# A change to a kernel

A Trainium2 kernel in raw Bass. Each change is traced through the code before it is run; then its result is given, and at the end why.

## The inputs

From the reference program:

~~~python
kernel_name = 'mk_decoder_postln_d1_seqx_r4_3ec612'
~~~

The reference program's inputs, by name, type and shape:

~~~text
x: float32 [8, 256, 256]
ctx_1024: float32 [8, 256, 256]
L0_attn_w_qkv: float32 [256, 768]
L0_attn_b_qkv: float32 [768]
L0_attn_w_proj: float32 [256, 256]
L0_attn_b_proj: float32 [256]
L0_xattn_Wq: float32 [256, 256]
L0_xattn_Wk: float32 [256, 256]
L0_xattn_Wv: float32 [256, 256]
L0_xattn_gru_wih: float32 [768, 256]
L0_xattn_gru_whh: float32 [768, 256]
L0_xattn_gru_bih: float32 [768]
L0_xattn_gru_bhh: float32 [768]
L0_xattn_slot_norm_w: float32 [256]
L0_xattn_input_norm_w: float32 [256]
L0_ffn_expert_sel: float32 [16, 256]
L0_ffn_keys: float32 [16, 256, 64]
L0_ffn_values: float32 [16, 64, 256]
L0_ffn_route_scale: float32 [1]
~~~

## The kernel

This version passes the check below. Parts that the changes do not touch are left out, as marked.

~~~python
from contextlib import ExitStack
import concourse.bass as bass
from concourse import mybir
F32, F32R, BF16 = mybir.dt.float32, mybir.dt.float32r, mybir.dt.bfloat16
ALU = mybir.AluOpType
ACT = mybir.ActivationFunctionType
AX = mybir.AxisListType
B, T, D = 8, 256, 256
P = 128
H, DH = 16, 16
NT = T // P
NC = D // P
G3 = 3 * D
NE, EH, TOPK = 16, 64, 4
NH = NE * EH // P
ITERS = 3
PAIRS = B // 2
LN_EPS, RMS_EPS = 1e-5, 1e-6
MASKED = -1e30
HI, LO = 0, 1
# ... lines 21 to 24 left out
LEAD = 4
TAIL = 8
K_ROWS = 2 * 3 * DH
# ... lines 28 to 34 left out
def after(engine, signal, count):
    if count > 0:
        engine.wait_ge(signal, count)
def decoder_layer(nc, x, xT, ctx, w_qkv, w_proj, wq, wk, wv, wihT, whhT, eselT, keys, values, cols, lines, out):
    stack = ExitStack()
    with stack:
        def sb(name, shape, dt=F32, where=stack):
            return where.enter_context(nc.sbuf_tensor(name, shape, dt))
        def sem(name):
            return stack.enter_context(nc.semaphore(name))
        events = []
        passed = sem("passed")
        def event(name, per, step=1):
            events.append((sem(name), per * step))
            return events[-1][0]
        ident = sb("ident", [P, P])
# ... lines 51 to 56 left out
        qk_w_hl = sb("qk_w_hl", [P, 2, NC, D], F32R)
        v_w_hl = sb("v_w_hl", [P, 2, NC, G3], F32R)
        whhT_hl = sb("whhT_hl", [P, 2, NC, G3], F32R)
        eselT_hl = sb("eselT_hl", [P, 2, NC, NE], F32R)
        cols_sb = sb("cols_sb", [P, 21])
        lines_sb = sb("lines_sb", [P, 2, D])
        bq_col, bih_col, bhh_col = cols_sb[:, 0:4], cols_sb[:, 4:10], cols_sb[:, 10:16]
        slot_col, input_col, route_col = cols_sb[:, 16:18], cols_sb[:, 18:20], cols_sb[:, 20:21]
        bv_row, bp_row = lines_sb[:, 0, :], lines_sb[:, 1, :]
        brz_col = sb("brz_col", [P, 4])
        x1T = sb("x1T", [P, NC, B * T])
        s1 = ExitStack()
        sa = ExitStack()
        wqkv_hl = sb("wqkv_hl", [P, 2, 3, NC, D], F32R, where=sa)
        xT_in = sb("xT_in", [P, NC, 2 * T], where=sa)
        xT_hl = sb("xT_hl", [P, 2, NC, 2 * T], F32R, where=sa)
        q_hl = sb("q_hl", [P, 2, 2, NC, T], F32R, where=sa)
        k_hl = sb("k_hl", [P, 2, 2, NC, T], F32R, where=sa)
# ... lines 75 to 91 left out
        q_op = sb("q_op", [K_ROWS + 1, 2, 2, H // 2, T], F32R, where=sq_op)
# ... lines 93 to 106 left out
        k_op = sb("k_op", [K_ROWS + 1, 2, H // 2, T], F32R, where=s1)
# ... lines 108 to 117 left out
        st_wq = sb("st_wq", [P, NC, D], where=s0)
        st_wk = sb("st_wk", [P, NC, D], where=s0)
        st_wv = sb("st_wv", [P, NC, D], where=s0)
        st_ihT = sb("st_ihT", [P, NC, G3], where=s0)
        st_hhT = sb("st_hhT", [P, NC, G3], where=s0)
        st_esel = sb("st_esel", [P, NC, NE], where=s0)
# ... lines 124 to 153 left out
        gate = sb("gate", [P, NT, NE])
        gsum = sb("gsum", [P, NT])
# ... lines 156 to 161 stand in the diff
        s_inv = sb("s_inv", [P, 2, NT], where=s2)
        tot = sb("tot", [P, T], where=s2)
# ... lines 164 to 170 left out
        bank = [stack.enter_context(nc.psum_tensor(f"bank{n}", [P, 512], F32)) for n in range(8)]
        def halves(b):
            return bank[b][:, :].rearrange("p (a n) -> p a n", a=2)
        w_in = [sem(f"w_in{n}") for n in range(9)]
        consts = sem("consts")
        prep_mm = sem("prep_mm")
        prep_act = sem("prep_act")
        prep_pool = sem("prep_pool")
        prep_dve = sem("prep_dve")
        ffn_in, ffn_hi, ffn_lo = sem("ffn_in"), sem("ffn_hi"), sem("ffn_lo")
        x_arr = [sem(f"x_arr{j}") for j in range(2)]
        xT_arr, xT_hi, xT_lo = sem("xT_arr"), sem("xT_hi"), sem("xT_lo")
        xr_ok = sem("xr_ok")
# ... lines 184 to 189 stand in the diff
        neg_mm, neg_ok = sem("neg_mm"), sem("neg_ok")
        neg_in = [sem(f"neg_in{h}") for h in range(2)]
        t_mm, exp_ok, sel_ok, pv_mm = sem("t_mm"), sem("exp_ok"), sem("sel_ok"), sem("pv_mm")
        a_ok, yT_mm, inv_ok, yn_ok = sem("a_ok"), sem("yT_mm"), sem("inv_ok"), sem("yn_ok")
        y_mm, y_hi, y_lo = sem("y_mm"), sem("y_hi"), sem("y_lo")
        pr_mm, u1_ok = sem("pr_mm"), sem("u1_ok")
        ln1, var1, rstd1, x1_ok = sem("ln1"), sem("var1"), sem("rstd1"), sem("x1_ok")
        x1T_mm, x1T_ok = sem("x1T_mm"), sem("x1T_ok")
# ... lines 198 to 223 left out
        cross_chain, expert_chain = sem("cross_chain"), sem("expert_chain")
# ... lines 225 to 228 left out
        BESIDE = {(0, 0): [("neg", 4, 1), ("k", 2, 2)], (0, 1): [("k", 2, 3)], (1, 1): [("yT", 2, -1)],
                  (2, 0): [("neg", 4, 2), ("v", 2, 2)], (2, 1): [("y", 2, -1)],
                  (3, 0): [("x1T", 2, -2)], (3, 1): [("pr", 2, -1)],
# ... lines 232 to 238 stand in the diff
            work = []
            for name, per, first in BESIDE.get((place, third), ()):
                low, high = BOUNDS[name]
                if low <= per * period + first < high:
# ... lines 243 to 246 left out
        for quad in QUADS_AND_TAIL:
            for third in range(3):
                for name, n in beside(quad, third):
                    turn += turn % 2 == 0 and (name, n) == ("x1T", B - 1)
                    for part in range(2 if name == "yT" else 1):
                        b = 6 + turn % 2
                        BESIDE_BANK[name, n, part], BESIDE_FREE[name, n, part] = b, freed[b]
                        freed[b] = {"neg": (neg_ok, n + 1), "k": (k_lo, n + 1), "q": (q_lo, n + 1), "v": (v_ok, n + 1),
# ... lines 255 to 260 stand in the diff
            return jobs + [(("vg", 3 * j + g), vg[g], vg_lo, 6, 6 + 3 * j + g + 1) for g in range(3)]
        def front(u):
# ... lines 263 to 301 left out
        def bank_free(jobs, i, key, final=False):
            at = [job[0] for job in jobs].index(key)
# ... lines 304 to 308 left out
        def split3(pe, dst, left, right, first, last):
            for n, (a, b) in enumerate(PASSES):
                mm = pe.matmul(dst, left(a), right(b), start=first and n == 0, stop=last and n == 2,
                               skip_group_check=True)
            return mm
# ... lines 314 to 319 left out
        def f32(ap):
            return ap.bitcast(F32)
        block = stack.enter_context(nc.Block())
        @block.sync
        def _(sp):
            def rows(w, n):
                return w.rearrange("(c p) n -> p c n", p=P)
# ... lines 327 to 329 left out
            def load_xT(pair):
                after(sp, xT_lo, 2 * pair)
                sp.dma_start(xT_in[:, :, :], rows(xT[pair, :, :], NC)).then_inc(xT_arr, 16)
            def rows_of(mem, n):
                return mem[n, :, :, :].rearrange("s (a d) w -> s d a w", a=3)
            def write_q(pair, b):
                sp.wait_ge(q_lo, 2 * pair + 2)
                dst = rows_of(q_rows, 2 * pair + b)
                hi = f32(q_hl[:, HI, b, :, :]).rearrange("p c t -> p (c t)")
                for part in range(2):
                    sp.dma_start(dst[:, :, part, :], hi).then_inc(rows_out[b], 16)
                sp.dma_start(dst[:, :, 2, :], f32(q_hl[:, LO, b, :, :]).rearrange("p c t -> p (c t)")).then_inc(rows_out[b], 16)
            def write_k(pair, b):
                sp.wait_ge(k_lo, 2 * pair + 2)
                dst = rows_of(k_rows, 2 * pair + b)
                hi = f32(k_hl[:, HI, b, :, :]).rearrange("p c t -> p (c t)")
                for part in range(0, 3, 2):
# ... lines 347 to 353 stand in the diff
                    sp.dma_start(f32(q_op[48 * e:48 * e + 48, n % 2, e, pairs, :]).rearrange("p q t -> p (q t)"),
                                 q_rows[n, :, :, :].rearrange("(s e) r w -> e r s w", e=2)[e, :, 2 * half:2 * half + 2, :]
                                 ).then_inc(ops_in[n % 2][half], 16)
                sp.dma_start(f32(k_op[0:K_ROWS, n % 2, pairs, :]).rearrange("p q t -> p (q t)"),
                             k_rows[n, :, :, :].rearrange("(s e) r w -> (e r) s w", e=2)[:, 2 * half:2 * half + 2, :]
                             ).then_inc(ops_in[n % 2][half], 16)
            def maxima(hh):
                n, half = hh // 2, hh % 2
                sp.wait_ge(neg_ok, hh + 1)
                for e in range(2):
                    sp.dma_start(f32(q_op[K_ROWS:K_ROWS + 1, n % 2, e, 4 * half:4 * half + 4, :]),
# ... lines 365 to 372 stand in the diff
            sp.dma_start(lines_sb[:, :, :], lines.rearrange("p (a n) -> p a n", a=2)).then_inc(w_in[4], 16)
            sp.dma_start(st_wv[:, :, :], rows(wv, NC)).then_inc(w_in[6], 16)
            sp.dma_start(st_ihT[:, :, :], rows(wihT, NC)).then_inc(w_in[6], 16)
# ... lines 376 to 388 stand in the diff
            for quad in QUADS_AND_TAIL:
                period, place = divmod(quad, 8)
                if 0 <= quad < QUADS - 8:
                    for signal, count in events[quad::QUADS - 8]:
                        sp.sem_inc(signal, count)
                if quad == QUADS - 10:
# ... lines 395 to 401 stand in the diff
                    if 2 <= 2 * period < B:
                        load_x(2 * period)
                elif place == 1 and 1 <= period + 1 < PAIRS:
                    write_k(period + 1, 0)
# ... lines 406 to 408 left out
                elif place == 3 and 1 <= period + 1 < PAIRS:
                    write_k(period + 1, 1)
                elif place == 4:
                    if 2 <= 2 * period + 2 < B:
                        operands(2 * period + 2, 1)
# ... lines 414 to 421 stand in the diff
                if quad % 2 == 0 and 0 <= quad // 2 + 1 < 2 * B:
                    maxima(quad // 2 + 1)
# ... lines 424 to 431 left out
            sp.dma_start(st_keys[:, :, :], rows(keys, NC)).then_inc(ffn_in, 16)
            sp.dma_start(st_values[:, :, :], rows(values, NH)).then_inc(ffn_in, 16)
# ... lines 434 to 440 left out
            for j in range(2):
                sp.wait_ge(stored[j], 16 * (PAIRS + 1))
        @block.gpsimd
        def _(pool):
            pool.memset(mean_col[:, :], 1.0 / D).then_inc(consts, 1)
            pool.memset(ident[:, :], 0.0).then_inc(consts, 1)
            pool.memset(mask32[:, :], 0.0).then_inc(consts, 1)
            pool.wait_ge(consts, 3)
            pool.affine_select(out=ident[:, :], in_=ident[:, :], compare_op=ALU.not_equal, fill=1.0,
                               base=0, pattern=[[-1, P]], channel_multiplier=1).then_inc(consts, 1)
            pool.affine_select(out=mask32[:, :], in_=mask32[:, :], compare_op=ALU.is_ge, fill=MASKED,
                               base=0, pattern=[[-1, P]], channel_multiplier=1).then_inc(consts, 1)
            pool.wait_ge(consts, 5)
            pool.tensor_copy(ident16[:, :], ident[:, :]).then_inc(consts, 1)
# ... lines 455 to 471 stand in the diff
            def text_lo(piece):
                pool.wait_ge(xT_hi, piece + 1)
                pool.tensor_tensor(xT_hl[:, LO, piece % 2, :], xT_in[:, piece % 2, :], f32(xT_hl[:, HI, piece % 2, :]),
                                   ALU.subtract).then_inc(xT_lo, 1)
# ... lines 476 to 480 left out
            def causal(tile, quad, third):
                pool.wait_ge(exp_ok, 3 * quad + third + 1)
# ... lines 483 to 491 left out
            def next_slots_lo(i, j):
                pool.wait_ge(sl_hi, due(UNITS, i, UNITS + j + 1))
                pool.tensor_tensor(slots_hl[:, j, LO, :, :], x1T[:, :, bass.ds((i + 1) * (2 * T) + j * T, T)],
                                   f32(slots_hl[:, j, HI, :, :]), ALU.subtract).then_inc(sl_lo, 1)
# ... lines 496 to 499 left out
            def first_context(quad):
# ... lines 501 to 505 left out
                    next_slots_lo(-1, 1)
                elif quad == QUADS + 2:
# ... lines 508 to 514 stand in the diff
                period, place = divmod(quad, 8)
                if place == 5 and 1 <= period + 2 < PAIRS:
                    text_lo(2 * (period + 2))
# ... lines 518 to 531 left out
                first_context(quad)
            pool.wait_ge(x1T_ok, B)
# ... lines 534 to 545 stand in the diff
                    j = u % 2
                    pool.wait_ge(at_hi, due(UNITS, i, u + 1))
                    pool.tensor_tensor(attn_hl[:, j, LO, :, :], attn[:, j, :, :],
                                                    f32(attn_hl[:, j, HI, :, :]), ALU.subtract).then_inc(at_lo, 1)
                for u in range(UNITS):
# ... lines 551 to 560 left out
                    if last and u < 4:
                        part, staged = ((keys_hl, st_keys), (values_hl, st_values))[u // 2]
                        half = slice(u % 2 * (NC if u < 2 else NH) // 2, (u % 2 + 1) * (NC if u < 2 else NH) // 2)
# ... lines 564 to 575 left out
            def experts(i, first=False):
                for j in range(2):
                    for g in range(4):
                        n = 4 * j + g
                        pool.wait_ge(h_hi, due(8, i, n + 1))
                        pool.tensor_tensor(hid_hl[:, j, LO, 2 * g:2 * g + 2, :], hid[:, g, :, :],
                                           f32(hid_hl[:, j, HI, 2 * g:2 * g + 2, :]), ALU.subtract).then_inc(h_lo, 1)
# ... lines 583 to 590 left out
        def _(act):
            def copy(dst, src, **kw):
                return act.activation(dst, src, ACT.Copy, **kw)
            act.wait_ge(consts, 1)
# ... lines 595 to 613 stand in the diff
                copy(negT[:, hh % 2, :], bank[BESIDE_BANK["neg", hh, 0]][0:8, 0:T]).then_inc(neg_ok, 1)
            def exps(quad, third):
                act.wait_ge(t_mm, 3 * quad + third + 1)
                after(act, pv_mm, quad - 2)
# ... lines 618 to 620 left out
            def heads_out(n, half):
                act.wait_ge(pv_mm, 4 * n + 2 * half + 2)
                after(act, yT_mm, 2 * n)
                copy(a_sb[:, half, :], bank[4 + half][:, :]).then_inc(a_ok, 1)
# ... lines 625 to 668 left out
            def scale(i, u):
                act.wait_ge(rb_mm, due(UNITS, i, u + 1))
                copy(rs_bc[:, u % 2, :], bank[1][:, 0:T]).then_inc(rb_ok, 1)
# ... lines 672 to 678 left out
            def attn_hi(i, u):
                j = u % 2
                act.wait_ge(at_ok, due(UNITS, i, u + 1))
                copy(attn_hl[:, j, HI, :, :], attn[:, j, :, :]).then_inc(at_hi, 1)
# ... lines 683 to 689 stand in the diff
                elif quad == QUADS - 4:
                    context_text_hi(-1, 0, True)
                    copy(slots_hl[:, 0, HI, :, :], next_text(-1, 0)).then_inc(sl_hi, 1)
# ... lines 693 to 699 left out
                elif quad == QUADS:
                    context_values_hi(-1, 0, 2, True)
                    context_text_hi(-1, 1, True)
                    copy(slots_hl[:, 1, HI, :, :], next_text(-1, 1)).then_inc(sl_hi, 1)
# ... lines 704 to 711 left out
                elif quad == QUADS + 4:
                    scale(-1, UNITS)
                    soft(-1, UNITS)
                elif quad == QUADS + 7:
# ... lines 716 to 746 stand in the diff
                    act.wait_ge(prep_pool, 1)
                for third in range(3):
                    key = place, third
                    if place % 2 == 0 and third == 1 and 0 <= quad // 2 + 1 < 2 * B:
# ... lines 751 to 787 left out
            def cross(i, last=False):
# ... lines 789 to 812 left out
                for u in range(UNITS):
# ... lines 814 to 826 left out
                        context_squares(i, 1)
                    if last and u < 4:
# ... lines 829 to 835 stand in the diff
                    if u + 1 < UNITS:
                        attn_hi(i, u + 1)
# ... lines 838 to 916 left out
        def _(dve):
            def sub_hi(dst, src, hi):
                return dve.tensor_tensor(dst, src, f32(hi), ALU.subtract)
            prep = [0]
            def step(ins):
                ins.then_inc(prep_dve, 1)
                prep[0] += 1
                dve.wait_ge(prep_dve, prep[0])
# ... lines 925 to 930 stand in the diff
                                         ALU.add, ALU.subtract).then_inc(lo, 1)
            def queries_lo(n, b):
                operand_lo(n, q_hl, bq_col[:, n % 2:n % 2 + 1], q_hi, q_lo, b)
            def keys_lo(n, b):
                operand_lo(n, k_hl, bq_col[:, NC + n % 2:NC + n % 2 + 1], k_hi, k_lo, b)
            def values_out(n, b):
                dve.wait_ge(v_mm, n + 1)
                after(dve, pv_mm, 4 * (n - 2))
                for t in range(NT):
                    r = dve.tensor_tensor(v_aug[:, n % 3, t, :, 0:DH], halves(b)[:, t, :].rearrange("p (h d) -> p h d", d=DH),
                                          bv_row[:, :].rearrange("p (h d) -> p h d", d=DH), ALU.add)
                r.then_inc(v_ok, 1)
            def maxima(quad, third):
                hh, s2 = quad // 2, quad % 2
                fill = 3 * quad + third
# ... lines 946 to 974 left out
                dve.tensor_tensor(u1[:, n % 2, :, :], halves(BESIDE_BANK["pr", n, 0]), x_in[:, n % 2, :, :], ALU.add).then_inc(u1_ok, 1)
# ... lines 976 to 999 left out
            def context_keys_lo(r, j, first=False):
                dve.wait_ge(kT_hi, due(2, r, 2 + j + 1))
                src = halves(context_bank(("kT", j), first))
                for c in range(NC):
                    ins = dve.scalar_tensor_tensor(kT_hl[:, j, LO, c, :], src[:, c, :], slot_col[:, c:c + 1],
                                                   f32(kT_hl[:, j, HI, c, :]), ALU.mult, ALU.subtract)
                ins.then_inc(kT_lo, 1)
            def context_values_lo(r, j, g, first=False):
                dve.wait_ge(vg_hi, due(6, r, 6 + 3 * j + g + 1))
                src = halves(context_bank(("vg", 3 * j + g), first))
                for row, size, t in VG_ROWS[g]:
                    rows = slice(2 * g + row, 2 * g + row + size)
                    ins = dve.scalar_tensor_tensor(vg_hl[:, j, LO, rows, :], src[:, row:row + size, :], c_rs[:, j, t:t + 1],
# ... lines 1013 to 1052 left out
            def first_context(quad):
# ... lines 1054 to 1077 left out
                    soft(-1, UNITS)
                elif quad == QUADS + 5:
                    soft_sum(-1, UNITS)
# ... lines 1081 to 1125 stand in the diff
                        keys_lo(2 * period + 2, BESIDE_BANK["k", 2 * period + 2, 0])
                    elif key == (0, 2) and 2 <= 2 * period + 3 < B:
                        keys_lo(2 * period + 3, BESIDE_BANK["k", 2 * period + 3, 0])
                    elif key == (1, 0) and 0 <= 2 * period - 2 < B:
# ... lines 1130 to 1135 left out
                    elif key == (2, 1) and 1 <= 2 * period + 2 < B:
                        values_out(2 * period + 2, BESIDE_BANK["v", 2 * period + 2, 0])
                    elif key == (2, 2) and 0 <= 2 * period - 1 < B:
                        heads_lo(2 * period - 1)
                    elif key == (3, 2) and 0 <= 2 * period - 1 < B:
# ... lines 1141 to 1147 stand in the diff
                    elif key == (5, 2) and 0 <= 2 * period < B:
                        inverse_sums(2 * period)
                        heads(2 * period, 0)
                    elif key == (6, 0) and 0 <= 2 * period < B:
# ... lines 1152 to 1354 left out
        def _(pe):
            def project(b, n, pair, which):
                for c in range(NC):
                    mm = split3(pe, bank[b][:, :], lambda a: wqkv_hl[:, a, which, c, n * P:(n + 1) * P],
                                lambda a: xT_hl[:, a, c, :], c == 0, c == 1)
                return mm
            def values_of(b, n):
                j = n % 2
                for t in range(NT):
                    at = j * T + t * P
                    for c in range(NC):
                        mm = split3(pe, halves(b)[:, t, :], lambda a: xT_hl[:, a, c, at:at + P],
                                    lambda a: wqkv_hl[:, a, 2, c, :], c == 0, c == 1)
                mm.then_inc(v_mm, 1)
# ... lines 1369 to 1376 stand in the diff
                        for e in range(2):
                            pe.matmul(bank[b][:, (2 * c + e) * P:(2 * c + e + 1) * P], q_op[0:K_ROWS, n % 2, e, pair_of(quad, c), 0:P],
                                      k_op[0:K_ROWS, n % 2, pair_of(quad, c), 0:P], start=c + e == 0, stop=False, skip_group_check=True)
                    mm = pe.matmul(bank[b][:, :].rearrange("p (h n) -> p h n", h=4), ident16[:, :], mask16[:, :, :],
# ... lines 1381 to 1388 left out
            def turned(quad, third):
                n, fill = quad // 4, 3 * quad + third
# ... lines 1391 to 1533 left out
            def first_context(quad):
# ... lines 1535 to 1558 left out
                elif quad == QUADS + 4:
                    scales(-1, UNITS, True)
# ... lines 1561 to 1596 stand in the diff
                        heads(quad - 1)
                    for name, n in beside(quad, third):
# ... lines 1599 to 1624 left out
            def cross(i, last=False):
# ... lines 1626 to 1650 left out
                for u in range(UNITS):
# ... lines 1652 to 1658 left out
                        context_text(i, 0)
                    if u + 1 < UNITS:
# ... lines 1661 to 1667 stand in the diff
                            transpose4(pe, FIRST_TEXT[j], lambda t, c: x2[:, j * NT + t, c * P:(c + 1) * P]).then_inc(tT_mm, 1)
                    if u == 4 and not last:
# ... lines 1670 to 1778 left out
~~~

## The check

Each version is built for the chip and then run in the instruction-level simulator with its race detector on. The run must end, and the outputs must be finite and agree with the reference within bounds. A version can fail by a data race, a semaphore race, a deadlock, NaN or inf, wrong values, a read of memory that it has not written, or a refusal by the build. The simulator fills memory that was never written with NaN and refuses most reads of bytes that still belong to an earlier tile.

## Change 1, to the kernel above

~~~diff
--- before.py
+++ after.py
@@ -156,6 +156,10 @@
         ginv = sb("ginv", [P, NT])
         gateT_hl = sb("gateT_hl", [P, 2, T], F32R)
         spread = sb("spread", [P, NH, P], F32R)
+        sp0 = ExitStack()
+        spot = sb("spot", [P, 6, K_ROWS], F32R, where=sp0)
+        spot_col = sb("spot_col", [P, 2, DH], where=sp0)
+        sp0.close()
         s2 = ExitStack()
         s_max = sb("s_max", [P, 2, NT], where=s2)
         s_sum = sb("s_sum", [P, 2, NT], where=s2)
@@ -184,6 +188,9 @@
         q_mm, q_hi, q_lo = sem("q_mm"), sem("q_hi"), sem("q_lo")
         k_mm, k_hi, k_lo = sem("k_mm"), sem("k_hi"), sem("k_lo")
         v_mm, v_ok = sem("v_mm"), sem("v_ok")
+        xT_first = [sem(f"xT_first{b}") for b in range(2)]
+        spot_in, spot_ok = sem("spot_in"), sem("spot_ok")
+        set_mm, set_q, set_k = sem("set_mm"), sem("set_q"), sem("set_k")
         rows_out = [sem(f"rows_out{b}") for b in range(2)]
         ops_in = [[sem(f"ops_in{b}{h}") for h in range(2)] for b in range(2)]
         n_mm, max_ok = sem("n_mm"), sem("max_ok")
@@ -232,7 +239,7 @@
                   (4, 0): [("neg", 4, 3), ("v", 2, 3)], (5, 1): [("yT", 2, 0)],
                   (6, 0): [("neg", 4, 4), ("q", 2, 4)], (6, 1): [("y", 2, 0)],
                   (7, 0): [("x1T", 2, -1), ("q", 2, 5)], (7, 1): [("pr", 2, 0)]}
-        BOUNDS = {"neg": (0, 16), "k": (2, 8), "q": (2, 8), "v": (1, 8), "yT": (0, 8), "y": (0, 8), "pr": (0, 8), "x1T": (0, 8)}
+        BOUNDS = {"neg": (0, 16), "k": (2, 8), "q": (2, 8), "v": (2, 8), "yT": (0, 8), "y": (0, 8), "pr": (0, 8), "x1T": (0, 8)}
         QUADS_AND_TAIL = range(-LEAD, QUADS + TAIL)
         def beside(quad, third):
             period, place = divmod(quad, 8)
@@ -255,6 +262,8 @@
                                     "yT": (yn_ok, 2 * n + part + 1), "y": (y_lo, n + 1), "pr": (u1_ok, n + 1),
                                     "x1T": (x1T_ok, n + 1)}[name]
                         turn += 1
+        def set_bank(n, use):
+            return 2 + (3 * n + use) % 4
         def context(j):
             cT, kT, *vg = ((0, 1, 3, 2, 0), (1, 0, 3, 6, 7))[j]
             jobs = [(("cT", j), cT, cT_lo, 2, 2 + j + 1), (("kT", j), kT, kT_lo, 2, 2 + j + 1)]
@@ -347,7 +356,7 @@
                     sp.dma_start(dst[:, :, part, :], hi).then_inc(rows_out[b], 16)
                 sp.dma_start(dst[:, :, 1, :], f32(k_hl[:, LO, b, :, :]).rearrange("p c t -> p (c t)")).then_inc(rows_out[b], 16)
             def operands(n, half):
-                sp.wait_ge(rows_out[n % 2], 16 * 6 * (n // 2 + 1))
+                sp.wait_ge(rows_out[n % 2], 16 * 6 * (n // 2))
                 after(sp, t_mm, 3 * (4 * (n - 2) + 2 * half + 2))
                 pairs = slice(4 * half, 4 * half + 4)
                 for e in range(2):
@@ -365,8 +374,9 @@
                                  f32(negT[4 * e:4 * e + 4, hh % 2, :])).then_inc(neg_in[hh % 2], 16)
             sp.dma_start(cols_sb[:, :], cols).then_inc(w_in[0], 16)
             sp.dma_start(st_qkv[:, 0, :, :], rows(w_qkv[0, :, :], NC)).then_inc(w_in[1], 16)
-            load_xT(0)
+            sp.dma_start(xT_in[:, :, 0:T], rows(xT[0, :, :], NC)[:, :, 0:T]).then_inc(xT_first[0], 16)
             sp.dma_start(st_qkv[:, 1, :, :], rows(w_qkv[1, :, :], NC)).then_inc(w_in[2], 16)
+            sp.dma_start(xT_in[:, :, T:], rows(xT[0, :, :], NC)[:, :, T:]).then_inc(xT_first[1], 16)
             sp.dma_start(st_qkv[:, 2, :, :], rows(w_qkv[2, :, :], NC)).then_inc(w_in[3], 16)
             sp.dma_start(st_wk[:, :, :], rows(wk, NC)).then_inc(w_in[5], 16)
             sp.dma_start(st_wq[:, :, :], rows(wq, NC)).then_inc(w_in[5], 16)
@@ -376,13 +386,6 @@
             sp.dma_start(st_hhT[:, :, :], rows(whhT, NC)).then_inc(w_in[7], 16)
             sp.dma_start(st_proj[:, :, :], rows(w_proj, NC)).then_inc(w_in[8], 16)
             sp.dma_start(st_esel[:, :, :], rows(eselT, NC)).then_inc(w_in[8], 16)
-            write_q(0, 0)
-            write_k(0, 0)
-            sp.wait_ge(consts, 15)
-            operands(0, 0)
-            operands(0, 1)
-            write_q(0, 1)
-            write_k(0, 1)
             load_xT(1)
             load_x(0)
             load_x(1)
@@ -395,7 +398,7 @@
                     for j in range(2):
                         sp.dma_start(c_in[:, j, :, :], ctx[j, :, :].rearrange("(t p) d -> p t d", p=P)).then_inc(c_arr[j], 16)
                 if place == 0:
-                    if 1 <= 2 * period + 1 < B:
+                    if 3 <= 2 * period + 1 < B:
                         operands(2 * period + 1, 1)
                     if 1 <= period + 1 < PAIRS:
                         write_q(period + 1, 0)
@@ -414,8 +417,7 @@
                     if 2 <= 2 * period + 1 < B:
                         load_x(2 * period + 1)
                 elif place == 6:
-                    if 1 <= 2 * period + 3 < B:
-                        after(sp, consts, 17 if period == -1 else 0)
+                    if 3 <= 2 * period + 3 < B:
                         operands(2 * period + 3, 0)
                     if 2 <= period + 3 < PAIRS:
                         load_xT(period + 3)
@@ -455,17 +457,26 @@
             for e in range(4):
                 pool.tensor_copy(mask16[:, e, :], mask32[:, :]).then_inc(consts, 1)
             pool.memset(half_neg[:, :], -0.5).then_inc(consts, 1)
+            pool.memset(f32(spot[:, :, :]), 0.0).then_inc(consts, 1)
+            pool.wait_ge(consts, 12)
+            pool.wait_ge(spot_in, 1)
+            def rows_of_part(kind, e, part):
+                at = 3 * DH * e + DH * part
+                pool.tensor_copy(spot[:, kind, at:at + DH], spot_col[:, e, :]).then_inc(spot_ok, 1)
             for e in range(2):
-                pool.memset(f32(q_op[:, 0, e, :, :]), 0.0).then_inc(consts, 1)
-            pool.wait_ge(consts, 13)
+                for part in range(2):
+                    rows_of_part(e, e, part)
+                rows_of_part(2 + e, e, 2)
+                for part in range(0, 3, 2):
+                    rows_of_part(4, e, part)
+                rows_of_part(5, e, 1)
+            pool.wait_ge(spot_ok, 12)
             for batch in range(2):
                 pool.memset(f32(k_op[K_ROWS:K_ROWS + 1, batch, :, :]), 1.0).then_inc(consts, 1)
-            pool.wait_ge(consts, 15)
-            for e in range(2):
-                pool.memset(f32(q_op[:, 1, e, :, :]), 0.0).then_inc(consts, 1)
+            pool.wait_ge(consts, 14)
             for batch in range(3):
                 pool.memset(v_aug[:, batch, :, :, :], 1.0).then_inc(consts, 1)
-            pool.wait_ge(consts, 20)
+            pool.wait_ge(consts, 17)
             def rstd(i, var, ev, std, k, slot):
                 pool.wait_ge(var, due(2, i, k))
                 pool.tensor_tensor(std[:, 1, :], std[:, 0, :], half_neg[:, :], ALU.pow).then_inc(ev, 1)
@@ -508,7 +519,7 @@
                     slot_norm(-1, UNITS)
                 elif quad == QUADS + 4:
                     slot_norm(-1, UNITS + 1)
-            pool.wait_ge(prep_act, 7)
+            pool.wait_ge(prep_act, 5)
             pool.tensor_tensor(wproj_hl[:, LO, :, :], st_proj[:, :, :], f32(wproj_hl[:, HI, :, :]), ALU.subtract).then_inc(prep_pool, 1)
             pool.wait_ge(w_in[4], 16)
             for quad in QUADS_AND_TAIL:
@@ -534,12 +545,12 @@
             pool.memset(spread32[:, :, :], 0.0).then_inc(consts, 1)
             pool.memset(f32(gateT_hl[:, :, :]), 0.0).then_inc(consts, 1)
             pool.memset(prb[:, :, NE:], -1.0).then_inc(consts, 1)
-            pool.wait_ge(consts, 23)
+            pool.wait_ge(consts, 20)
             for n, off in enumerate((0, 32)):
                 rows = spread32[off:off + 32, :, :].rearrange("p c (e m) -> p (c e) m", e=2)
                 pool.affine_select(out=rows, in_=rows, compare_op=ALU.not_equal, fill=1.0, base=0,
                                    pattern=[[-1, NE], [0, EH]], channel_multiplier=1).then_inc(consts, 1)
-            pool.wait_ge(consts, 25)
+            pool.wait_ge(consts, 22)
             pool.tensor_copy(spread[:, :, :], spread32[:, :, :]).then_inc(consts, 1)
             def cross(i, last=False):
                 def attn_lo(u):
@@ -595,19 +606,34 @@
             copy(warm[:, :], mean_col[:, :])
             def text_hi(piece):
                 pair, c = divmod(piece, 2)
-                act.wait_ge(xT_arr, 16 * (pair + 1))
+                act.wait_ge(xT_arr, 16 * pair)
                 after(act, v_mm, 2 * pair)
                 copy(xT_hl[:, HI, c, :], xT_in[:, c, :]).then_inc(xT_hi, 1)
             def operand_hi(n, mm, hl, bias, hi, b):
                 pair, c = divmod(n, 2)
                 act.wait_ge(mm, n + 1)
+                if pair == 1:
+                    act.wait_ge(set_mm, 24)
                 for batch in range(2):
-                    after(act, rows_out[batch], 16 * 6 * pair)
+                    after(act, rows_out[batch], 16 * 6 * (pair - 1))
                 act.activation(hl[:, HI, :, c, :], halves(b), ACT.Identity, bias=bias).then_inc(hi, 1)
             def queries_hi(n, b):
                 operand_hi(n, q_mm, q_hl, bq_col[:, n % 2:n % 2 + 1], q_hi, b)
             def keys_hi(n, b):
                 operand_hi(n, k_mm, k_hl, bq_col[:, NC + n % 2:NC + n % 2 + 1], k_hi, b)
+            def first_text_hi(batch):
+                act.wait_ge(xT_first[batch], 16)
+                copy(xT_hl[:, HI, :, batch * T:(batch + 1) * T], xT_in[:, :, batch * T:(batch + 1) * T]).then_inc(xT_hi, 1)
+            def first_operand_hi(batch, mm, hl, bias, hi, b):
+                act.wait_ge(mm, batch + 1)
+                for c in range(NC):
+                    r = act.activation(hl[:, HI, batch, c, :], halves(b)[:, c, :], ACT.Identity, bias=bias[:, c:c + 1])
+                r.then_inc(hi, 1)
+            def set_queries(n):
+                batch, s = divmod(n, 4)
+                for e in range(2):
+                    act.wait_ge(set_mm, 3 * n + e + 1)
+                    copy(q_op[0:K_ROWS, batch, e, 2 * s:2 * s + 2, :], halves(set_bank(n, e))[0:K_ROWS, :, :]).then_inc(set_q, 1)
             def maxima_out(hh):
                 act.wait_ge(neg_mm, hh + 1)
                 after(act, neg_in[hh % 2], 32 * (hh // 2))
@@ -683,7 +709,7 @@
             def first_context(quad):
                 if quad == QUADS - 7:
                     for batch in range(2):
-                        act.wait_ge(rows_out[batch], 16 * 6 * PAIRS)
+                        act.wait_ge(rows_out[batch], 16 * 6 * (PAIRS - 1))
                     context_squares(-1, 0)
                 elif quad == QUADS - 6:
                     context_squares(-1, 1)
@@ -716,31 +742,39 @@
                     attn_hi(-1, UNITS)
             act.wait_ge(w_in[1], 16)
             copy(wqkv_hl[:, HI, 0, :, :], st_qkv[:, 0, :, :], scale=float(DH) ** -0.5).then_inc(prep_act, 1)
-            text_hi(0)
-            text_hi(1)
             for n in (1, 2):
+                first_text_hi(n - 1)
                 act.wait_ge(w_in[1 + n], 16)
                 copy(wqkv_hl[:, HI, n, :, :], st_qkv[:, n, :, :]).then_inc(prep_act, 1)
             act.wait_ge(prep_dve, 1)
-            for n in range(2):
-                queries_hi(n, 4 + n)
-            for n in range(2):
-                keys_hi(n, 6 + n)
-            for c in range(NC):
-                act.wait_ge(prep_mm, 1)
-                act.activation(qk_w_hl[:, HI, c, :], halves(3)[:, c, :], ACT.Identity, scale=input_col[:, c:c + 1]).then_inc(prep_act, 1)
+            first_operand_hi(0, q_mm, q_hl, bq_col[:, 0:NC], q_hi, 4)
+            first_operand_hi(0, k_mm, k_hl, bq_col[:, NC:2 * NC], k_hi, 6)
+            first_operand_hi(1, q_mm, q_hl, bq_col[:, 0:NC], q_hi, 5)
+            set_queries(0)
+            first_operand_hi(1, k_mm, k_hl, bq_col[:, NC:2 * NC], k_hi, 7)
+            for n in range(1, 4):
+                set_queries(n)
             act.wait_ge(w_in[7], 16)
             copy(whhT_hl[:, HI, :, :], st_hhT[:, :, :]).then_inc(prep_act, 1)
             act.wait_ge(w_in[8], 32)
             copy(wproj_hl[:, HI, :, :], st_proj[:, :, :]).then_inc(prep_act, 1)
             copy(eselT_hl[:, HI, :, :], st_esel[:, :, :]).then_inc(prep_act, 1)
-            for c in range(NC):
-                for half, blocks in enumerate((slice(0, 4 * P), slice(4 * P, G3))):
-                    act.wait_ge(prep_mm, 2 + 2 * c + half)
-                    act.activation(v_w_hl[:, HI, c, blocks], bank[4 + 2 * c + half][:, 0:blocks.stop - blocks.start],
-                                   ACT.Identity, scale=input_col[:, c:c + 1]).then_inc(prep_act, 1)
+            def context_weights_hi():
+                act.wait_ge(prep_mm, 1)
+                for c in range(NC):
+                    act.activation(qk_w_hl[:, HI, c, :], halves(6)[:, c, :], ACT.Identity, scale=input_col[:, c:c + 1]).then_inc(prep_act, 1)
+                for c in range(NC):
+                    for half, blocks in enumerate((slice(0, 4 * P), slice(4 * P, G3))):
+                        act.wait_ge(prep_mm, 2 + 2 * c + half)
+                        act.activation(v_w_hl[:, HI, c, blocks], bank[7 - half][:, 0:blocks.stop - blocks.start],
+                                       ACT.Identity, scale=input_col[:, c:c + 1]).then_inc(prep_act, 1)
             for quad in QUADS_AND_TAIL:
                 period, place = divmod(quad, 8)
+                if quad in (-4, -3):
+                    for n in range(2):
+                        set_queries(2 * quad + 12 + n)
+                if quad == -3:
+                    context_weights_hi()
                 if quad == 0:
                     act.wait_ge(prep_mm, 5)
                     act.wait_ge(prep_dve, 15)
@@ -829,7 +863,7 @@
                         part, staged = ((keys_hl, st_keys), (values_hl, st_values))[u // 2]
                         half = slice(u % 2 * (NC if u < 2 else NH) // 2, (u % 2 + 1) * (NC if u < 2 else NH) // 2)
                         act.wait_ge(ffn_in, 32)
-                        act.wait_ge(consts, 26)
+                        act.wait_ge(consts, 23)
                         copy(part[:, HI, half, :], staged[:, half, :]).then_inc(ffn_hi, 1)
                     if u == 4 and not last:
                         context_text_hi(i, 0)
@@ -925,6 +959,20 @@
             def text_lo(piece):
                 dve.wait_ge(xT_hi, piece + 1)
                 sub_hi(xT_hl[:, LO, piece % 2, :], xT_in[:, piece % 2, :], xT_hl[:, HI, piece % 2, :]).then_inc(xT_lo, 1)
+            def first_text_lo(batch):
+                dve.wait_ge(xT_hi, batch + 1)
+                at = slice(batch * T, (batch + 1) * T)
+                sub_hi(xT_hl[:, LO, :, at], xT_in[:, :, at], xT_hl[:, HI, :, at]).then_inc(xT_lo, 1)
+            def first_operand_lo(batch, hl, bias, hi, lo, b):
+                dve.wait_ge(hi, batch + 1)
+                for c in range(NC):
+                    r = dve.scalar_tensor_tensor(hl[:, LO, batch, c, :], halves(b)[:, c, :], bias[:, c:c + 1],
+                                                 f32(hl[:, HI, batch, c, :]), ALU.add, ALU.subtract)
+                r.then_inc(lo, 1)
+            def set_keys(n):
+                batch, s = divmod(n, 4)
+                dve.wait_ge(set_mm, 3 * n + 3)
+                dve.tensor_copy(k_op[0:K_ROWS, batch, 2 * s:2 * s + 2, :], halves(set_bank(n, 2))[0:K_ROWS, :, :]).then_inc(set_k, 1)
             def operand_lo(n, hl, bias, hi, lo, b):
                 dve.wait_ge(hi, n + 1)
                 dve.scalar_tensor_tensor(hl[:, LO, :, n % 2, :], halves(b), bias, f32(hl[:, HI, :, n % 2, :]),
@@ -1081,45 +1129,58 @@
                 elif quad == QUADS + 7:
                     totals(-1, UNITS)
                     weights(-1, UNITS)
+            dve.wait_ge(consts, 5)
+            dve.tensor_reduce(spot_col[:, :, :].rearrange("p e d -> p (e d)"), ident[:, :].rearrange("p (s m) -> p m s", s=4),
+                              AX.X, ALU.add).then_inc(spot_in, 1)
             dve.wait_ge(w_in[0], 16)
             step(dve.tensor_scalar(bq_col[:, 0:NC], bq_col[:, 0:NC], float(DH) ** -0.5, None, ALU.mult))
             dve.wait_ge(prep_act, 1)
             step(dve.scalar_tensor_tensor(wqkv_hl[:, LO, 0, :, :], st_qkv[:, 0, :, :], float(DH) ** -0.5,
                                           f32(wqkv_hl[:, HI, 0, :, :]), ALU.mult, ALU.subtract))
-            text_lo(0)
-            text_lo(1)
             for n in (1, 2):
+                first_text_lo(n - 1)
                 dve.wait_ge(prep_act, 1 + n)
                 step(sub_hi(wqkv_hl[:, LO, n, :, :], st_qkv[:, n, :, :], wqkv_hl[:, HI, n, :, :]))
-            for n in range(2):
-                queries_lo(n, 4 + n)
-            for n in range(2):
-                keys_lo(n, 6 + n)
+            first_operand_lo(0, q_hl, bq_col[:, 0:NC], q_hi, q_lo, 4)
+            first_operand_lo(0, k_hl, bq_col[:, NC:2 * NC], k_hi, k_lo, 6)
+            first_operand_lo(1, q_hl, bq_col[:, 0:NC], q_hi, q_lo, 5)
+            set_keys(0)
+            first_operand_lo(1, k_hl, bq_col[:, NC:2 * NC], k_hi, k_lo, 7)
+            set_keys(1)
             step(dve.tensor_tensor(brz_col[:, :], bih_col[:, 0:4], bhh_col[:, 0:4], ALU.add))
             step(dve.tensor_scalar(brz_col[:, :], brz_col[:, :], 0.5, None, ALU.mult))
             step(dve.tensor_scalar(slot_col[:, :], slot_col[:, :], float(D) ** -0.5, None, ALU.mult))
-            for c in range(NC):
-                dve.wait_ge(prep_act, 5)
-                step(dve.scalar_tensor_tensor(qk_w_hl[:, LO, c, :], halves(3)[:, c, :], input_col[:, c:c + 1],
-                                              f32(qk_w_hl[:, HI, c, :]), ALU.mult, ALU.subtract))
             dve.wait_ge(w_in[4], 16)
-            dve.wait_ge(consts, 20)
-            values_out(0, 2)
-            dve.wait_ge(prep_act, 6)
-            step(sub_hi(whhT_hl[:, LO, :, :], st_hhT[:, :, :], whhT_hl[:, HI, :, :]))
-            dve.wait_ge(prep_act, 8)
-            step(sub_hi(eselT_hl[:, LO, :, :], st_esel[:, :, :], eselT_hl[:, HI, :, :]))
-            for c in range(NC):
-                for half, blocks in enumerate((slice(0, 4 * P), slice(4 * P, G3))):
-                    dve.wait_ge(prep_act, 9 + 2 * c + half)
-                    step(dve.scalar_tensor_tensor(v_w_hl[:, LO, c, blocks], bank[4 + 2 * c + half][:, 0:blocks.stop - blocks.start],
-                                                  input_col[:, c:c + 1], f32(v_w_hl[:, HI, c, blocks]), ALU.mult, ALU.subtract))
+            dve.wait_ge(consts, 17)
+            set_keys(2)
+            values_out(0, 6)
+            set_keys(3)
+            values_out(1, 7)
+            def context_weights_lo():
+                for c in range(NC):
+                    dve.wait_ge(prep_act, 7 + c)
+                    step(dve.scalar_tensor_tensor(qk_w_hl[:, LO, c, :], halves(6)[:, c, :], input_col[:, c:c + 1],
+                                                  f32(qk_w_hl[:, HI, c, :]), ALU.mult, ALU.subtract))
+                for c in range(NC):
+                    for half, blocks in enumerate((slice(0, 4 * P), slice(4 * P, G3))):
+                        dve.wait_ge(prep_act, 9 + 2 * c + half)
+                        step(dve.scalar_tensor_tensor(v_w_hl[:, LO, c, blocks], bank[7 - half][:, 0:blocks.stop - blocks.start],
+                                                      input_col[:, c:c + 1], f32(v_w_hl[:, HI, c, blocks]), ALU.mult, ALU.subtract))
             for quad in QUADS_AND_TAIL:
                 period, place = divmod(quad, 8)
                 for third in range(3):
                     key = place, third
                     if quad + LEAD < QUADS:
                         maxima(quad + LEAD, third)
+                    if quad in (-4, -3) and third < 2:
+                        set_keys(2 * quad + 12 + third)
+                    if (quad, third) == (-3, 2):
+                        context_weights_lo()
+                    if (quad, third) == (-1, 2):
+                        dve.wait_ge(prep_act, 4)
+                        step(sub_hi(whhT_hl[:, LO, :, :], st_hhT[:, :, :], whhT_hl[:, HI, :, :]))
+                        dve.wait_ge(prep_act, 6)
+                        step(sub_hi(eselT_hl[:, LO, :, :], st_esel[:, :, :], eselT_hl[:, HI, :, :]))
                     if key == (0, 0) and 0 <= 2 * period - 2 < B:
                         variance(2 * period - 2)
                     elif key == (0, 1) and 2 <= 2 * period + 2 < B:
@@ -1141,7 +1202,7 @@
                         residual(2 * period - 1)
                     elif key == (4, 0) and 0 <= 2 * period - 1 < B:
                         variance(2 * period - 1)
-                    elif key == (5, 0) and 1 <= 2 * period + 3 < B:
+                    elif key == (5, 0) and 2 <= 2 * period + 3 < B:
                         values_out(2 * period + 3, BESIDE_BANK["v", 2 * period + 3, 0])
                     elif key == (5, 1) and 0 <= 2 * period - 1 < B:
                         norm(2 * period - 1)
@@ -1369,8 +1430,11 @@
             def natural(quad, third):
                 n, fill = quad // 4, 3 * quad + third
                 b = fill % 2
-                if third == 0 and quad % 2 == 0:
-                    pe.wait_ge(ops_in[n % 2][quad // 2 % 2], 16 * 3 * (n // 2 + 1))
+                if third == 0 and n < 2:
+                    pe.wait_ge(set_q, 2 * quad + 2)
+                    pe.wait_ge(set_k, quad + 1)
+                elif third == 0 and quad % 2 == 0:
+                    pe.wait_ge(ops_in[n % 2][quad // 2 % 2], 16 * 3 * (n // 2))
                 after(pe, max_ok, fill - 1)
                 if third == 0:
                     for c in range(2):
@@ -1561,36 +1625,80 @@
                     state(-1, UNITS, ("hn",), True)
                 elif quad == QUADS + 7:
                     totals(-1, UNITS, True)
+            def project_first(b, batch, which):
+                for m in range(NC):
+                    for c in range(NC):
+                        mm = split3(pe, halves(b)[:, m, :], lambda a: wqkv_hl[:, a, which, c, m * P:(m + 1) * P],
+                                    lambda a: xT_hl[:, a, c, batch * T:(batch + 1) * T], c == 0, c == 1)
+                mm.then_inc((q_mm, k_mm)[which], 1)
+            def set_rows(n):
+                batch, s = divmod(n, 4)
+                if n == 0:
+                    pe.wait_ge(spot_ok, 12)
+                if s == 0:
+                    pe.wait_ge(q_lo, batch + 1)
+                    pe.wait_ge(k_lo, batch + 1)
+                for use in range(3):
+                    fill = 3 * n + use
+                    b = set_bank(n, use)
+                    if fill < 4:
+                        pe.wait_ge(q_lo, 1 + fill // 3)
+                    elif (fill - 4) % 3 == 2:
+                        pe.wait_ge(set_k, (fill - 4) // 3 + 1)
+                    else:
+                        pe.wait_ge(set_q, 2 * ((fill - 4) // 3) + (fill - 4) % 3 + 1)
+                    rows = slice(32 * s, 32 * s + 32)
+                    hl, high, low = (q_hl, use, 2 + use) if use < 2 else (k_hl, 4, 5)
+                    pe.matmul(bank[b][0:K_ROWS, :], spot[rows, high, :], hl[rows, HI, batch, :, :], start=True, stop=False)
+                    pe.matmul(bank[b][0:K_ROWS, :], spot[rows, low, :], hl[rows, LO, batch, :, :], start=False, stop=True
+                              ).then_inc(set_mm, 1)
+            def context_weights():
+                pe.wait_ge(w_in[5], 32)
+                pe.wait_ge(v_ok, 1)
+                for c in range(NC):
+                    for o in range(NC):
+                        mm = pe.matmul(halves(6)[:, c, :], st_wk[:, o, c * P:(c + 1) * P], st_wq[:, o, :], start=o == 0, stop=o == 1)
+                mm.then_inc(prep_mm, 1)
+                pe.wait_ge(w_in[6], 32)
+                pe.wait_ge(v_ok, 2)
+                for c in range(NC):
+                    for half, (lo, size) in enumerate(((0, 512), (512, 256))):
+                        after(pe, prep_dve, (0, 9, 10, 11)[2 * c + half])
+                        for o in range(NC):
+                            mm = pe.matmul(bank[7 - half][:, 0:size], st_wv[:, o, c * P:(c + 1) * P], st_ihT[:, o, lo:lo + size],
+                                           start=o == 0, stop=o == 1)
+                        mm.then_inc(prep_mm, 1)
             pe.wait_ge(prep_dve, 2)
+            pe.wait_ge(xT_lo, 1)
+            project_first(4, 0, 0)
+            pe.wait_ge(prep_dve, 3)
+            project_first(6, 0, 1)
             pe.wait_ge(xT_lo, 2)
-            for n in range(2):
-                project(4 + n, n, 0, 0).then_inc(q_mm, 1)
-            pe.wait_ge(prep_dve, 3)
-            for n in range(2):
-                project(6 + n, n, 0, 1).then_inc(k_mm, 1)
+            project_first(5, 1, 0)
+            set_rows(0)
+            project_first(7, 1, 1)
+            set_rows(1)
             pe.wait_ge(prep_dve, 4)
-            values_of(2, 0)
-            pe.wait_ge(w_in[5], 32)
-            for c in range(NC):
-                for o in range(NC):
-                    mm = pe.matmul(halves(3)[:, c, :], st_wk[:, o, c * P:(c + 1) * P], st_wq[:, o, :], start=o == 0, stop=o == 1)
-            mm.then_inc(prep_mm, 1)
-            pe.wait_ge(w_in[6], 32)
-            for c in range(NC):
-                for half, (lo, size) in enumerate(((0, 512), (512, 256))):
-                    pe.wait_ge((q_lo, k_lo)[c], half + 1)
-                    for o in range(NC):
-                        mm = pe.matmul(bank[4 + 2 * c + half][:, 0:size], st_wv[:, o, c * P:(c + 1) * P], st_ihT[:, o, lo:lo + size],
-                                       start=o == 0, stop=o == 1)
-                    mm.then_inc(prep_mm, 1)
-            pe.wait_ge(consts, 20)
+            pe.wait_ge(k_lo, 1)
+            values_of(6, 0)
+            set_rows(2)
+            set_rows(3)
+            pe.wait_ge(k_lo, 2)
+            values_of(7, 1)
+            pe.wait_ge(consts, 17)
             for quad in QUADS_AND_TAIL:
                 for third in range(3):
                     if quad + LEAD < QUADS:
                         natural(quad + LEAD, third)
-                    if quad == -LEAD and third == 0:
-                        pe.wait_ge(prep_dve, 15)
-                        pe.wait_ge(v_ok, 1)
+                    if quad in (-4, -3) and third < 2:
+                        set_rows(2 * quad + 12 + third)
+                    if (quad, third) == (-3, 2):
+                        context_weights()
+                    if (quad, third) == (-2, 0):
+                        pe.wait_ge(prep_dve, 13)
+                    if (quad, third) == (0, 0):
+                        pe.wait_ge(set_q, 16)
+                        pe.wait_ge(set_k, 8)
                     if 0 <= quad < QUADS:
                         turned(quad, third)
                     if third == 2 and 0 <= quad - 1 < QUADS:
@@ -1661,7 +1769,7 @@
                         totals(i, u + 1)
                         state(i, u + 1)
                     if u == 4 and last:
-                        pe.wait_ge(consts, 26)
+                        pe.wait_ge(consts, 23)
                         pe.wait_ge(rb_ok, due(UNITS, i, UNITS))
                         pe.wait_ge(sc_ok, due(UNITS, i, UNITS))
                         for j in range(2):
~~~

### Trace

1. Hunks in order.
- SBUF: `spot` [P,6,96] F32R and `spot_col` [P,2,16], in a scope closed before `s2`.
- Seven new semaphore names; `BOUNDS["v"]` now starts at 2; `set_bank` gives banks 2 to 5.
- SP: the `operands` wait drops one pair; the first `xT_in` load is split in two; the first pair's row writes are removed.
- Pool: the `q_op` memsets are removed, `spot` is built, and `consts` counts move to 12, 14, 17, 20, 22, 23.
- ACT: `first_text_hi`, `first_operand_hi`, `set_queries` and `context_weights_hi` (banks 6, 7); `prep_act` is renumbered.
- DVE: the matching `_lo` routines, `set_keys`, `context_weights_lo`, and the `whhT`/`eselT` low parts moved to (-1,2).
- PE: `project_first`, `set_rows`, `context_weights`, and new waits at (-2,0) and (0,0).

2. Do the `consts` numbers hold? Three memsets, two selects, `ident16`, four `mask16` and `half_neg` make 11; `spot` makes 12. Two `k_op` rows give 14 and three `v_aug` give 17. Three late memsets give 20, two selects 22 and the copy 23. Every changed wait matches.

3. Is `spot` right? The reduce of `ident` viewed `p (s m) -> p m s`, s=4, gives 1 where p%32 equals m, so column 16e+d marks p%32 = 16e+d. `rows_of_part` runs 6 times per e, which is the 12 of `spot_ok`. Kinds 0 and 1 place high q at parts 0 and 1, kinds 2 and 3 low q at part 2, kind 4 high k at parts 0 and 2, kind 5 low k at part 1. `write_q` and `write_k` use that same order. The copies follow `consts` 12 and `spot_in` 1, and PE waits `spot_ok` 12.

4. Does dropping the zero fill leave `q_op` unwritten? `set_queries(n)` writes all 96 rows for each e and pairs 2s, 2s+1. n = 0..3 fills batch 0 and n = 4..7 batch 1, with zeros in the other e's 48 rows. Row 96 comes from the SP `maxima` DMA, and the printed `natural` reads `0:K_ROWS` only. Later `operands` writes overwrite just rows 48e to 48e+47, leaving the zeros.

5. Are banks 2 to 5 reused safely? Fills 0 to 3 use banks 2, 3, 4, 5. Fill 2 waits `q_lo` 1, the release of bank 4; fill 3 waits `q_lo` 2, the release of bank 5. Fill 6 waits `set_k` 1, fill 12 waits `set_k` 3, and fill 23 (19%3 = 1) waits `set_q` 14. Each names the reader of fill minus 4. Both matmuls of one fill share row tile 32s, and neighbouring fills use different banks.

6. Can the prologue deadlock? PE issues q0, k0, q1, rows 0, k1, rows 1, values 0, rows 2, rows 3, values 1. ACT does q0, k0, q1, `set_queries(0)`, k1, then 1 to 3. DVE does the low parts in that order, then `set_keys(2)`, `values_out(0,6)`, `set_keys(3)`, `values_out(1,7)`. Rows 2 need `set_k` 1 and `set_q` 3 and 4, all of which come from rows 0 and 1. In the loop, rows 7 need `set_k` 6, which DVE gives at (-4,1) after a `natural(0,1)` already issued. No cycle forms.

7. Pair 1 and the shifted counts. `operand_hi` for pair 1 waits `set_mm` 24 = 8*3, so `q_hl` and `k_hl` are free. `rows_out` for n=2 is 96*1 with six DMAs from pair 1; `ops_in` for n=2 is 48. `xT_arr` for pair 1 is 16, the first `load_xT`. `xT_hi` and `xT_lo` stand at 2 after the two batches, as the later piece numbers expect. These agree.

8. Does `spot` share bytes with something live? It is overlaid by `s2` names such as `s_max`, whose printed uses belong to cross attention. Where earlier scopes close is in left-out lines, so nothing is charged to it.

9. The `prep_act` numbers: `wqkv` 1 to 3, `whhT` 4, `wproj` 5, `eselT` 6, `qk_w` c=0 is 7, c=1 is 8, then `v_w` 9 to 12. Pool's 5 and DVE's 4 and 6 match. `prep_dve`: after `slot_col` it is 7, `qk_w` 8 and 9, `v_w` 10 to 13, then 14 and 15. PE's waits 9, 10, 11 and 13 release banks 6 and 7 to it correctly.

10. Do ACT and DVE ever meet in one bank of the context weights? ACT runs `act.activation(qk_w_hl[:, HI, c, :], halves(6)[:, c, :], ...)` for c=0 and then c=1, with no wait on DVE between. DVE runs `dve.wait_ge(prep_act, 7 + c)` and reads `halves(6)[:, c, :]`. For c=0 the wait is 7, met when ACT's c=0 ends. ACT's next instruction is c=1, a read of columns 256 to 511 of bank 6 on all 128 partitions. DVE then reads columns 0 to 255 of that same bank. Nothing orders DVE's c=0 with ACT's c=1.

11. Could timing or an earlier line separate them? Both hang on `prep_mm` 1 from PE's `context_weights` at (-3,2). ACT waits for it before c=0; DVE reaches its wait after `maxima(1, 2)`, whose matmuls PE issued before `context_weights`. Whether DVE arrives just in time depends on that work, but no semaphore excludes overlap. The removed DVE loop used `dve.wait_ge(prep_act, 5)` for both c, and 5 was then the count after ACT's c=1, so both ACT reads were over. That guard is gone. The Trainium skill's PSUM page states that ScalarE read against VectorE read on one bank and quadrant is a collision even at disjoint columns, and that the pair needs ordering.

12. The neighbours: `v_w` uses bank 7 for half 0 and bank 6 for half 1, one ACT read each before DVE's wait, so ACT is then in the other bank. At (c=0, half 1) PE waits `prep_dve` 9 before writing bank 6. `first_operand_hi` signals only after both chunks, which separates it from its `_lo`. Only the `qk_w` loop is exposed.

13. Counts, row layout, operand legality and waits for progress hold in the printed lines. The remaining fault is two engines in bank 6 with no order between them, met at quad -3 before any output exists. The forecast is a PSUM bank conflict reported as a data race; the residual doubt is whether the detector counts two reads at disjoint columns.

Verdict before the run: it fails with a data race (chance of passing: 21 in 100).

### Result

The version failed with a data race.

~~~text
PsumBankConflict: PSUM bank conflict (core 0): DVE READ(bank6) and the earlier Activation READ(bank6) both use PSUM bank 6, partitions 0-31, and nothing orders them: the earlier instruction is Activation instruction #36 and engine DVE is only synchronized with Activation instructions through #35.
Prior Instruction I-906 : ACT Activation out=[dt.float32r@qk_w_hl_set+256:[[1024, 128], [1, 256]]] in=[dt.float32@bank6_set+256:[[512, 128], [1, 256]], 0, dt.float32@cols_sb_set+19:[[21, 128], [1, 1]], 0] func=ActivationFunctionType.Identity  update:S[prep_act]++1
Current Instruction I-2083 : DVE TensorScalarPtr wait:S[prep_act]>=7 out=[dt.float32r@qk_w_hl_set+512:[[1024, 128], [1, 256]]] in=[dt.float32@bank6_set:[[512, 128], [1, 256]], dt.float32@cols_sb_set+18:[[21, 128], [1, 1]], dt.float32@qk_w_hl_set:[[1024, 128], [1, 256]]] op0=AluOpType.mult reverse0=False op1=AluOpType.subtract reverse1=False apply_transpose=False is_tensor_scalar_addr=False is_scalar_tensor_tensor=True is_tensor_tensor_scan=False negate_second_output=False  update:S[prep_dve]++1
~~~

## Trying a fix

Steps 10 and 11 name it: DVE I-2083 waits `prep_act` 7, which covers ACT's read of `bank6` columns 0-255 but not I-906, ACT #36, reading columns 256-511. The repair must make DVE wait for both ACT reads, count 8.

~~~diff
--- before.py
+++ after.py
@@ -1159,5 +1159,5 @@
             def context_weights_lo():
                 for c in range(NC):
-                    dve.wait_ge(prep_act, 7 + c)
+                    dve.wait_ge(prep_act, 8)
                     step(dve.scalar_tensor_tensor(qk_w_hl[:, LO, c, :], halves(6)[:, c, :], input_col[:, c:c + 1],
                                                   f32(qk_w_hl[:, HI, c, :]), ALU.mult, ALU.subtract))
~~~

Count 8 arrives only after both ACT reads of bank 6, so DVE starts there with ACT finished. ACT needs only `prep_mm` 1 for those reads, so the stronger wait adds no cycle, and no count moves. The `v_w` reads alternate banks and are gated by `prep_dve` 9, 10 and 11. The remaining risk is a second fault hidden behind this one, in the overlay of `spot` or in a left-out count. Chance of passing: 83 in 100.

The patched version passed the check.

The run confirms that the ordering at bank 6 suffices for the check, and shows no second fault behind it; the patched version was not run on a chip. The patch cures the fault. It gives up only the overlap of DVE's first `qk_w` read with ACT's second, which was the fault itself, and keeps the rest of the change. The try says that the repair must make DVE wait for count 8, but that is one of two possible orders: ACT's second read could instead wait for DVE's first, at `prep_dve` 8.

## Why change 1 failed

The deciding rule is in the Trainium skill's PSUM page: two engines on one bank and quadrant must be ordered, reads and disjoint columns included. Before the change, `dve.wait_ge(prep_act, 5)` for both c put both ACT reads of bank 3 before either DVE read.

A chip would be harmed if the reads overlap: that page measured ScalarE read against VectorE read raising `PSUM_COLLISION`, with colliding readers mostly getting wrong data. This kernel on a chip: not run.

The trace in hindsight. The forecast before the first run was right. Step 10 decided it, pairing ACT's c=1 read with DVE's c=0 read; step 11 correctly named the lost `prep_act, 5` guard.

Step 8 is false in "it is overlaid by `s2` names such as `s_max`, whose printed uses belong to cross attention": the printed code shows no use of `s_max` beyond its allocation. That step otherwise rested on left-out lines.

The recounts in steps 2, 3, 5 and 9 hold: `consts` 12, 14, 17, 20, 22, 23; `spot_ok` 12; fill 23 waiting `set_q` 14; `prep_act` 7 and 8 for the two `qk_w` chunks.

The first result settles the doubt in step 13: the checker does count two reads at disjoint columns. The trace named no second fault, and the patched version passed without one showing.

To carry over. When two engines access chunks of one PSUM bank in the same quadrant, check that every access by one is ordered before or after every access by the other, whichever columns they touch. A wait for the matching chunk alone does not order the other engine's next chunk.
